# A change to a kernel

A Trainium2 kernel in Tile. Each change is traced through the code before it is run; then its result is given, and at the end why.

## The inputs

The reference program's inputs, by name, type and shape:

~~~text
x: float32 [4, 1024, 1024]
fside_BxSxS_0: float32 [4, 1024, 1024]
cond_512: float32 [4, 256]
L0_cond_w: float32 [1024]
L0_cond_u: float32 [1024]
L0_ffn_weight: float32 [1024, 1024]
L0_ffn_bias: float32 [1024]
~~~

## The kernel

This version passes the check below.

~~~python
from contextlib import ExitStack
import math
import concourse.bass as bass
import concourse.tile as tile
from concourse import mybir
from concourse.masks import make_identity
from concourse._compat import with_exitstack
F32 = mybir.dt.float32
F32R = mybir.dt.float32r
AF = mybir.ActivationFunctionType
ALU = mybir.AluOpType
AX = mybir.AxisListType
E30 = math.exp(30.0)
G_MIN = 2.0**-40
F32_MAX = 3.4028234663852886e38
@with_exitstack
def kernel_body(
    ctx: ExitStack,
    tc: tile.TileContext,
    x: bass.AP,
    kv: bass.AP,
    time_emb: bass.AP,
    w: bass.AP,
    u: bass.AP,
    weight: bass.AP,
    bias: bass.AP,
    out: bass.AP,
):
    nc = tc.nc
    P = 128
    B, T, C = x.shape
    TD = time_emb.shape[1]
    NT = T // P
    NC = C // P
    H = 512
    NH = T // H
    PER = H // P
    const = ctx.enter_context(tc.tile_pool(name="const", bufs=1))
    gpool = ctx.enter_context(tc.tile_pool(name="gpool", bufs=3 * NC))
    rows = ctx.enter_context(tc.tile_pool(name="rows", bufs=2))
    gate_rows = ctx.enter_context(tc.tile_pool(name="gate_rows", bufs=3))
    resid = ctx.enter_context(tc.tile_pool(name="resid", bufs=2))
    work = ctx.enter_context(tc.tile_pool(name="work", bufs=2))
    eu_pool = ctx.enter_context(tc.tile_pool(name="eu_pool", bufs=3))
    own = ctx.enter_context(tc.tile_pool(name="own", bufs=2))
    den_pool = ctx.enter_context(tc.tile_pool(name="den_pool", bufs=3))
    num_pool = ctx.enter_context(tc.tile_pool(name="num_pool", bufs=3))
    ps_c = ctx.enter_context(tc.tile_pool(name="ps_c", bufs=1, space=bass.MemoryType.PSUM))
    ps_k = ctx.enter_context(tc.tile_pool(name="ps_k", bufs=1, space=bass.MemoryType.PSUM))
    ps_g = ctx.enter_context(tc.tile_pool(name="ps_g", bufs=1, space=bass.MemoryType.PSUM))
    ps_o = ctx.enter_context(tc.tile_pool(name="ps_o", bufs=2, space=bass.MemoryType.PSUM))
    ps_t = ctx.enter_context(tc.tile_pool(name="ps_t", bufs=1, space=bass.MemoryType.PSUM))
    k_rows = {}
    sg_rows = {}
    x_res = {}
    x_pairs = {}
    k_ps = {}
    sg_ps = {}
    dens = {}
    nums = {}
    eus = {}
    euks = {}
    gated = {}
    inits = {}
    prods = {}
    z_sb = {}
    turned = {}
    w_rows = {}
    def log_exp_tables():
        nc.scalar.preload_act_table_set("natural_log_exp_and_others")
    def column_block(t, g):
        b, cc = divmod(g, NC)
        return t[b, :, cc * P : (cc + 1) * P].rearrange("(n p) c -> p n c", p=P)
    def load_k(g):
        t = rows.tile([P, NT, P], F32, tag="k_rows", name=f"k_rows_{g}")
        nc.sync.dma_start(out=t, in_=column_block(kv, g))
        k_rows[g] = t
    def load_gate(g):
        t = gate_rows.tile([P, NT, P], F32, tag="sg_rows", name=f"sg_rows_{g}")
        nc.sync.dma_start(out=t, in_=column_block(x, g))
        sg_rows[g] = t
    def act_gate(g):
        nc.scalar.activation(sg_rows[g], sg_rows[g], AF.Sigmoid)
    def group(q):
        b, r = divmod(q, NH * NC)
        h, oc = divmod(r, NC)
        return b, h, oc
    def pair_of(t, q):
        b, h, oc = group(q)
        return t[b, h * H : (h + 1) * H, oc * P : (oc + 2) * P].rearrange(
            "(n p) c -> p n c", p=P
        )
    def hold(q, t):
        x_pairs[q] = t
        x_res[q], x_res[q + 1] = t[:, :, :P], t[:, :, P:]
    def stage(q):
        t = resid.tile([P, PER, 2 * P], F32, tag="x_res", name=f"staged_{q}")
        hold(q, t)
    def store(q):
        nc.sync.dma_start(out=pair_of(out, q), in_=x_pairs[q])
    def add_x(b, n):
        rows = slice(n * P, (n + 1) * P)
        nc.gpsimd.dma_start(
            out=out[b, rows, :], in_=x[b, rows, :], accum_op=ALU.add, max_dma_last_dim=8192
        )
    def column(tag, *shape):
        return const.tile([P, *shape], F32, tag=tag, name=tag)
    ident = column("ident", P)
    make_identity(nc, ident)
    setup = own.tile([P, T], F32, tag="euk", name="setup")
    wub_rows = setup[: 3 * NC, :P]
    ones = setup[:B, P : 2 * P]
    emb = setup[:B, 2 * P : 2 * P + TD]
    tf_col = const.tile([B, 1], F32, tag="tf_col", name="tf_col")
    tf_diag = const.tile([B, B], F32, tag="tf_diag", name="tf_diag")
    wub = column("wub", 3, NC)
    bias_col = wub[:, 2, :]
    half = column("half", B)
    neg_s = column("neg_s", B)
    ew = column("ew", NC)
    dec0 = column("dec0", NC)
    decay = column("decay", B, NC)
    gain = column("gain", B, NC)
    inv_g = column("inv_g", B, NC)
    ln_g = column("ln_g", B, NC)
    u_g = column("u_g", B, NC)
    top = column("top", B, NC)
    floor = column("floor", B, NC)
    bank = ps_c.tile([P, H], F32, tag="bank", name="bank")
    decay_ps = bank[:, : B * NC].rearrange("p (b n) -> p b n", n=NC)
    edge = column("edge", B, NC)
    def scalars_of_batches():
        nc.vector.memset(ones, 1.0)
        nc.vector.tensor_reduce(tf_col, emb, AX.X, ALU.add)
        nc.scalar.activation(tf_col, tf_col, AF.Sigmoid)
        log_exp_tables()
        nc.vector.tensor_scalar(tf_diag, ident[:B, :B], tf_col, None, ALU.mult)
        tf = ps_t.tile([P, B], F32, tag="turned", name="tf")
        nc.tensor.matmul(tf, ones, tf_diag, start=True, stop=True)
        return tf
    def scalars_of_channels():
        wub_ps = ps_g.tile([P, T], F32, tag="sgT", name="wub_ps")
        nc.tensor.transpose(wub_ps[:, : 3 * NC], wub_rows, ident[: 3 * NC, : 3 * NC])
        nc.vector.tensor_copy(wub, wub_ps[:, : 3 * NC].rearrange("p (i n) -> p i n", n=NC))
        nc.scalar.activation(ew, wub[:, 0, :], AF.Exp)
        nc.scalar.activation(dec0, ew, AF.Exp, scale=-1.0)
    def over_batches(t):
        return t.unsqueeze(1).to_broadcast([P, B, NC])
    def scalars_of_both(tf):
        nc.vector.tensor_scalar(half, tf, 0.5, 0.5, ALU.mult, ALU.add)
        nc.vector.tensor_mul(
            decay, over_batches(dec0), half.unsqueeze(2).to_broadcast([P, B, NC])
        )
        nc.vector.tensor_scalar(gain, decay, -1.0, 1.0, ALU.mult, ALU.add)
        nc.vector.scalar_tensor_tensor(gain, decay, 1.0, gain, ALU.add, ALU.mult)
        nc.vector.tensor_scalar(gain, gain, G_MIN, None, ALU.max)
        nc.scalar.activation(ln_g, gain, AF.Ln)
        nc.vector.tensor_copy(decay_ps, decay)
        nc.vector.reciprocal(inv_g, gain)
        nc.vector.tensor_sub(u_g, over_batches(wub[:, 1, :]), ln_g)
        nc.vector.tensor_scalar(top, inv_g, E30, None, ALU.mult)
        nc.vector.tensor_mul(edge, decay, inv_g)
    def scalars_needed_late(tf):
        nc.vector.tensor_scalar(floor, inv_g, 1e-8, None, ALU.mult)
        nc.vector.tensor_scalar(neg_s, tf, -0.2, -0.8, ALU.mult, ALU.add)
        nc.vector.tensor_scalar(neg_s, neg_s, 1.0 / C, None, ALU.mult)
    wT = const.tile([P, NC, C], F32R, tag="wT", name="wT")
    alpha = const.tile([P, NC], F32, tag="alpha", name="alpha")
    out_scale = column("out_scale", B, NC)
    shift = const.tile([P, 1], F32, tag="shift", name="shift")
    def load_weight(oc):
        wr = resid.tile([P, C], F32, tag="x_res", name=f"w_rows_{oc}")
        nc.sync.dma_start(out=wr, in_=weight[oc * P : (oc + 1) * P, :])
        w_rows[oc] = wr
    def prepare_weight(oc):
        wr = w_rows[oc]
        for h in range(NC // PER):
            tr = ps_o.tile([P, PER, P], F32, tag="po", name=f"wtr_{oc}_{h}")
            for j in range(PER):
                ic = h * PER + j
                nc.tensor.transpose(tr[:, j, :], wr[:, ic * P : (ic + 1) * P], ident)
            nc.scalar.activation(
                wT[:, h * PER : (h + 1) * PER, oc * P : (oc + 1) * P],
                tr,
                AF.Sign,
                scale=2.0**100,
                bias=shift,
            )
        nc.scalar.activation(wr, wr, AF.Abs, accum_out=alpha[:, oc : oc + 1])
    def out_scales():
        for b in range(B):
            nc.scalar.activation(
                out_scale[:, b, :], alpha, AF.Copy, scale=neg_s[:, b : b + 1]
            )
    def pe_transpose_k(g):
        kT = ps_k.tile([P, T], F32, tag="kT", name=f"kT_{g}")
        for s in range(NT):
            nc.tensor.transpose(kT[:, s * P : (s + 1) * P], k_rows[g][:, s, :], ident)
        k_ps[g] = kT
    def pe_transpose_gate(g):
        t = ps_g.tile([P, T], F32, tag="sgT", name=f"sgT_{g}")
        for s in range(NT):
            nc.tensor.transpose(t[:, s * P : (s + 1) * P], sg_rows[g][:, s, :], ident)
        sg_ps[g] = t
    def act_exponentials(g):
        b, cc = divmod(g, NC)
        den = den_pool.tile([P, T], F32, tag="den", name=f"den_{g}")
        nc.scalar.activation(den, k_ps[g], AF.Exp)
        dens[g] = den
    def act_own_exponentials(g):
        b, cc = divmod(g, NC)
        eu = eu_pool.tile([P, T], F32, tag="eu", name=f"eu_{g}")
        nc.scalar.activation(eu, k_ps[g], AF.Exp, bias=u_g[:, b, cc : cc + 1])
        eus[g] = eu
    def pool_clamp(g):
        nc.gpsimd.tensor_scalar(dens[g], dens[g], E30, 0.0, ALU.min, ALU.max)
    def dve_numerator_terms(g):
        num = num_pool.tile([P, T], F32, tag="num", name=f"num_{g}")
        nc.vector.scalar_tensor_tensor(num, dens[g], E30, k_ps[g], ALU.min, ALU.mult)
        nums[g] = num
    def dve_own_terms(g):
        b, cc = divmod(g, NC)
        euk = own.tile([P, T], F32, tag="euk", name=f"euk_{g}")
        nc.vector.scalar_tensor_tensor(
            euk, eus[g], top[:, b, cc : cc + 1], k_ps[g], ALU.min, ALU.mult
        )
        euks[g] = euk
    def decay_row(g):
        b, cc = divmod(g, NC)
        return decay_ps[:, b, cc : cc + 1].to_broadcast([P, T])
    def forward(g, t):
        nc.vector.tensor_tensor_scan(t, decay_row(g), t, 0.0, ALU.mult, ALU.add)
    def act_edge(g, t, which):
        b, cc = divmod(g, NC)
        init = work.tile([P, 1], F32, tag=which, name=f"{which}_{g}")
        nc.scalar.activation(
            init, t[:, T - 1 :], AF.Copy, scale=edge[:, b, cc : cc + 1]
        )
        inits[g, which] = init
    def backward(g, t, which):
        back = t[:, ::-1]
        nc.vector.tensor_tensor_scan(
            back, decay_row(g), back, inits[g, which], ALU.mult, ALU.add
        )
    def dma_own_numerator(g):
        nc.gpsimd.dma_start(out=nums[g], in_=euks[g], accum_op=ALU.add)
    def dve_denominator(g, ts=slice(0, T)):
        b, cc = divmod(g, NC)
        nc.vector.scalar_tensor_tensor(
            dens[g][:, ts], eus[g][:, ts], top[:, b, cc : cc + 1], dens[g][:, ts],
            ALU.min, ALU.add,
        )
    def floor_den(g, ts=slice(0, T), engine=nc.gpsimd):
        b, cc = divmod(g, NC)
        engine.tensor_scalar(
            dens[g][:, ts], dens[g][:, ts], F32_MAX, floor[:, b, cc : cc + 1],
            ALU.min, ALU.max,
        )
    def act_log(g, ts=slice(0, T)):
        b, cc = divmod(g, NC)
        nc.scalar.activation(
            eus[g][:, ts], dens[g][:, ts], AF.Ln, scale=gain[:, b, cc : cc + 1]
        )
    def act_reciprocal(g, ts=slice(0, T)):
        b, cc = divmod(g, NC)
        rec = eus[g][:, ts]
        nc.scalar.activation(
            rec, rec, AF.Exp, scale=-1.0, bias=ln_g[:, b, cc : cc + 1]
        )
    def den_product(g, ts=slice(0, T), engine=nc.gpsimd):
        engine.tensor_mul(dens[g][:, ts], dens[g][:, ts], eus[g][:, ts])
    def num_product(g, ts=slice(0, T), engine=nc.gpsimd):
        engine.tensor_mul(nums[g][:, ts], nums[g][:, ts], eus[g][:, ts])
    def dve_newton_gate(g, ts=slice(0, T)):
        den = dens[g][:, ts]
        nc.vector.scalar_tensor_tensor(
            den, den, -2.0, sg_ps[g][:, ts], ALU.add, ALU.mult
        )
    def gated_product(g, ts=slice(0, T), engine=nc.gpsimd):
        engine.tensor_mul(nums[g][:, ts], dens[g][:, ts], nums[g][:, ts])
    def act_hi(g, h):
        t = gpool.tile([P, 2, H], F32R, tag="gated", name=f"gated_{g}_{h}")
        nc.scalar.copy(t[:, 0, :], nums[g][:, h * H : (h + 1) * H])
        gated[divmod(g, NC) + (h,)] = t
    def lo_part(g, h, engine=nc.gpsimd):
        t = gated[divmod(g, NC) + (h,)]
        engine.tensor_sub(
            t[:, 1, :], nums[g][:, h * H : (h + 1) * H], t[:, 0, :].bitcast(F32)
        )
    def pe_product(q, blocks):
        b, h, oc = group(q)
        if q not in prods:
            prods[q] = ps_o.tile([P, H], F32, tag="po", name=f"po_{q}")
        for cc in blocks:
            for i in range(2):
                nc.tensor.matmul(
                    prods[q],
                    wT[:, cc, oc * P : (oc + 1) * P],
                    gated[b, cc, h][:, i, :],
                    start=(cc == 0 and i == 0),
                    stop=(cc == NC - 1 and i == 1),
                )
    def act_scale(q):
        b, h, oc = group(q)
        one = slice(oc, oc + 1)
        z = work.tile([P, H], F32, tag="z", name=f"z_{q}")
        nc.scalar.activation(
            z, prods[q], AF.Identity, scale=out_scale[:, b, one], bias=bias_col[:, one]
        )
        z_sb[q] = z
    def pe_turn(q):
        t = ps_t.tile([P, PER, P], F32, tag="turned", name=f"turned_{q}")
        for s in range(PER):
            nc.tensor.transpose(t[:, s, :], z_sb[q][:, s * P : (s + 1) * P], ident)
        turned[q] = t
    wide = {}
    x_rows = {}
    last = B - 1
    def load_x_rows(n, pool, tag):
        t = pool.tile([P, C], F32, tag=tag, name=f"x_rows_{n}")
        nc.sync.dma_start(out=t, in_=x[last, n * P : (n + 1) * P, :])
        x_rows[n] = t
    def pe_spread(column_of, bank, part):
        for j in range(PER):
            oc = part * PER + j
            nc.tensor.matmul(
                bank[:, j * P : (j + 1) * P],
                column_of(oc).to_broadcast([P, P]),
                ident,
                start=True,
                stop=True,
            )
    def pe_wide_product(n, part, blocks):
        h, s = divmod(n, PER)
        for cc in blocks:
            for i in range(2):
                nc.tensor.matmul(
                    wide[n, part],
                    gated[last, cc, h][:, i, s * P : (s + 1) * P],
                    wT[:, cc, part * H : (part + 1) * H],
                    start=(cc == 0 and i == 0),
                    stop=(cc == NC - 1 and i == 1),
                )
    def dve_add_bias(n):
        nc.vector.tensor_add(x_rows[n], x_rows[n], bias_rows)
    def columns(part):
        return slice(part * H, (part + 1) * H)
    def leave_wide(n, part):
        t = work.tile([P, H], F32, tag="z", name=f"wide_{n}_{part}")
        nc.vector.tensor_mul(t, wide[n, part], alpha_rows[:, columns(part)])
        xs = x_rows[n][:, columns(part)]
        nc.vector.tensor_add(xs, xs, t)
    def store_wide(n, part):
        rows = out[last, n * P : (n + 1) * P, columns(part)]
        nc.sync.dma_start(out=rows, in_=x_rows[n][:, columns(part)])
    def finish_wide(n):
        dve_add_bias(n)
        nc.sync.dma_start(out=out[last, n * P : (n + 1) * P, :], in_=x_rows[n])
    def act_leave(q):
        if q % 2 == 0:
            stage(q)
        nc.scalar.copy(x_res[q], turned[q])
        if q % 2 == 1:
            store(q - 1)
    steps = B * NC
    lag = NC + 1
    front, back = range(NC // 2), range(NC // 2, NC)
    parts = {g: [[] for _ in range(5)] for g in range(steps)}
    for g in range(lag, steps - NC + 1):
        q = 2 * (g - lag)
        parts[g][:4] = [(q, front)], [(q, back)], [(q + 1, front)], [(q + 1, back)]
    q = 2 * NH * NC
    pieces = [(i, part) for i in range(q, q + NH * NC) for part in (front, back)]
    for i, piece in enumerate(pieces):
        g, part = divmod(i + 4, 5)
        parts[steps - NC + g][part] = [piece]
    g = steps - NC + 1
    parts[g][0] = [(q, range(NC // 2, NC - 1))]
    parts[g][1].insert(0, (q, range(NC - 1, NC)))
    adds = {g: [] for g in range(steps + 1)}
    for b in range(B - 1):
        for n in range(NT):
            adds[min((b + 1) * NC + NC - 1 + n, steps)].append((b, n))
    with tc.manual_schedule():
        load_k(0)
        nc.sync.dma_start(out=emb, in_=time_emb)
        for i, v in enumerate((w, u, bias)):
            nc.sync.dma_start(
                out=wub_rows[i * NC : (i + 1) * NC, :],
                in_=v.rearrange("(n c) -> n c", c=P),
            )
        load_k(1)
        load_gate(0)
        load_gate(1)
        load_weight(0)
        nc.vector.memset(shift, 2.0**-60)
        tf = scalars_of_batches()
        scalars_of_channels()
        pe_transpose_k(0)
        act_exponentials(0)
        scalars_of_both(tf)
        act_own_exponentials(0)
        dve_numerator_terms(0)
        fresh, ready, scaled, leaving = [], [], [], []
        def product(pieces):
            for q, blocks in pieces:
                pe_product(q, blocks)
                if blocks[-1] == NC - 1:
                    fresh.append(q)
        def done():
            while fresh:
                ready.append(fresh.pop(0))
        def scale():
            while ready:
                scaled.append(ready.pop(0))
                act_scale(scaled[-1])
        def turn():
            if scaled:
                leaving.append(scaled.pop(0))
                pe_turn(leaving[-1])
        def leave():
            if leaving:
                act_leave(leaving.pop(0))
        for g in range(steps):
            b, cc = divmod(g, NC)
            final = g == steps - 1
            if g + 2 < steps:
                load_k(g + 2)
                load_gate(g + 2)
            if g + 1 < NC:
                load_weight(g + 1)
            if g == NC:
                out_scales()
            if final:
                for n in range(2):
                    load_x_rows(n, rows, "k_rows")
                for n in range(2, 4):
                    load_x_rows(n, gate_rows, "sg_rows")
            if g > 0:
                dve_denominator(g - 1)
                dma_own_numerator(g - 1)
            for i in adds[g]:
                add_x(*i)
            scale()
            done()
            if g > 1:
                act_hi(g - 2, 0)
                act_hi(g - 2, 1)
            product(parts[g][0])
            turn()
            if g > 0:
                floor_den(g - 1)
                act_log(g - 1)
            pool_clamp(g)
            if g > 1:
                lo_part(g - 2, 0)
                lo_part(g - 2, 1)
            forward(g, nums[g])
            act_edge(g, nums[g], "edge_num")
            if g > 0:
                act_reciprocal(g - 1)
                den_product(g - 1)
            dve_own_terms(g)
            scale()
            done()
            leave()
            if b == 0:
                prepare_weight(cc)
            if not final:
                pe_transpose_k(g + 1)
                act_exponentials(g + 1)
                act_own_exponentials(g + 1)
            scale()
            product(parts[g][1])
            turn()
            if final:
                alpha_rows = den_pool.tile([P, C], F32, tag="den", name="alpha_rows")
                for part in range(2):
                    spread = ps_o.tile([P, H], F32, tag="po", name=f"spread_{part}")
                    pe_spread(
                        lambda oc: out_scale[:, last, oc : oc + 1], spread, part
                    )
                    nc.scalar.copy(alpha_rows[:, part * H : (part + 1) * H], spread)
                early = ps_k.tile([P, 2, H], F32, tag="kT", name="early_k")
                for part in range(2):
                    wide[0, part] = early[:, part, :]
                pe_wide_product(0, 0, range(NC - 2))
            if g == 0:
                scalars_needed_late(tf)
            backward(g, nums[g], "edge_num")
            if final:
                dma_own_numerator(g)
            if g > 0:
                num_product(g - 1)
            forward(g, dens[g])
            act_edge(g, dens[g], "edge_den")
            leave()
            done()
            scale()
            product(parts[g][2])
            if g > 0:
                dve_newton_gate(g - 1)
            if g > 0 and not final:
                gated_product(g - 1)
            gates = (g + 1, g + 2) if cc % 2 == 1 and not final else ()
            if g == 0:
                gates = (0, 1)
            for i in gates:
                act_gate(i)
            if gates:
                log_exp_tables()
            pe_transpose_gate(g)
            product(parts[g][3])
            turn()
            if parts[g][4]:
                done()
            product(parts[g][4])
            if final:
                pe_wide_product(0, 1, range(NC - 2))
            leave()
            backward(g, dens[g], "edge_den")
            if not final:
                dve_numerator_terms(g + 1)
        g = steps - 1
        bias_rows = own.tile([P, C], F32, tag="euk", name="bias_rows")
        nc.sync.dma_start(out=bias_rows, in_=bias.unsqueeze(0).to_broadcast([P, C]))
        load_x_rows(4, gate_rows, "sg_rows")
        halves = [slice(h * H, (h + 1) * H) for h in range(NH)]
        for i in adds[steps]:
            add_x(*i)
        for part in range(2):
            wide[1, part] = ps_o.tile([P, H], F32, tag="po", name=f"early_o_{part}")
            pe_wide_product(1, part, range(NC - 2))
        wide[2, 0] = ps_t.tile([P, H], F32, tag="turned", name="early_t")
        pe_wide_product(2, 0, range(NC - 2))
        wide[2, 1] = bank
        pe_wide_product(2, 1, range(NC - 2))
        for ts in halves:
            dve_denominator(g, ts)
        for ts in halves:
            floor_den(g, ts, nc.vector)
            act_log(g, ts)
        for ts in halves:
            act_reciprocal(g, ts)
        gated_product(g - 1, engine=nc.vector)
        for h in range(NH):
            act_hi(g - 1, h)
        for h, ts in enumerate(halves):
            den_product(g, ts, nc.vector)
            num_product(g, ts, nc.vector)
            dve_newton_gate(g, ts)
            gated_product(g, ts, nc.vector)
            act_hi(g, h)
            lo_part(g - 1, h, nc.vector)
            lo_part(g, h, nc.vector)
        for n in range(5, NT):
            load_x_rows(n, eu_pool, "eu")
        waiting = [(n, part) for n in range(3) for part in range(2)]
        for cc in (NC - 2, NC - 1):
            for i in waiting:
                pe_wide_product(*i, [cc])
        for i in waiting:
            leave_wide(*i)
        early = ps_g.tile([P, 2, H], F32, tag="sgT", name="early_g")
        for part in range(2):
            wide[3, part] = early[:, part, :]
            pe_wide_product(3, part, range(NC))
        for n in range(3):
            finish_wide(n)
        for part in range(2):
            leave_wide(3, part)
        finish_wide(3)
        for n in range(4, NT):
            dve_add_bias(n)
            for part in range(2):
                wide[n, part] = ps_o.tile([P, H], F32, tag="po", name=f"po_{n}_{part}")
                pe_wide_product(n, part, range(NC))
                leave_wide(n, part)
                store_wide(n, part)
_INS = [
    'x', 'fside_BxSxS_0', 'cond_512', 'L0_cond_w', 'L0_cond_u', 'L0_ffn_weight', 'L0_ffn_bias'
]
_OUTS = [((4, 1024, 1024), 'float32')]
def kernel(**inputs):
    import numpy as _np
    import concourse.bacc as _bacc
    import concourse.tile as _tile
    from concourse import mybir as _mybir
    from concourse.bass_utils import run_bass_kernel_spmd as _run
    nc = _bacc.Bacc("TRN2", target_bir_lowering=False, num_devices=1)
    arrays, args = {}, []
    for name in _INS:
        a = _np.ascontiguousarray(inputs[name])
        arrays[f"in_{name}_dram"] = a
        args.append(nc.dram_tensor(f"in_{name}_dram", a.shape, _mybir.dt.from_np(a.dtype), kind="ExternalInput").ap())
    for i, (shape, dtype) in enumerate(_OUTS):
        dt = _mybir.dt.from_np(_np.dtype(dtype))
        args.append(nc.dram_tensor(f"out_{i}_dram", shape, dt, kind="ExternalOutput").ap())
    with _tile.TileContext(nc) as tc:
        kernel_body(tc, *args)
    r = _run(nc, [arrays], core_ids=[0])
    got = tuple(r.results[0][f"out_{i}_dram"] for i in range(len(_OUTS)))
    return got[0]
~~~

## The check

Each version is built for the chip and then run in the instruction-level simulator with its race detector on. The run must end, and the outputs must be finite and agree with the reference within bounds. A version can fail by a data race, a semaphore race, a deadlock, NaN or inf, wrong values, a read of memory that it has not written, or a refusal by the build. The simulator fills memory that was never written with NaN and refuses most reads of bytes that still belong to an earlier tile. Tile gives a tile its slot at its first write; tiles of one tag take their slots in the order in which the code first writes them, while other ready work may be reordered; a deadlock over slots is found when the kernel is built. The race detector takes semaphore waits and drains, with what follows from them, as order. Queue order serves between TensorE's matmuls and transposes, except in the row-tile case below; on another engine it does not order a compute instruction's write after an earlier compute instruction's read, whatever the distance. It also counts as data races, when nothing orders them, two engines on one PSUM bank and 32-partition quadrant, reads included; two matmuls from different row tiles of one tiling mode into one bank and quadrant; and two Pool instructions in which different Q7 cores both read or both write the same 16 partitions, the cores being counted from each operand's start partition. A wait on an engine's compute instruction covers its earlier compute instructions. Most reads of SBUF or PSUM bytes last written under another tensor's name are refused, padding included.

## Change 1, to the kernel above

~~~diff
--- before.py
+++ after.py
@@ -320,18 +320,30 @@
         t = pool.tile([P, C], F32, tag=tag, name=f"x_rows_{n}")
         nc.sync.dma_start(out=t, in_=x[last, n * P : (n + 1) * P, :])
         x_rows[n] = t
-    def pe_spread(column_of, bank, part):
-        for j in range(PER):
-            oc = part * PER + j
-            nc.tensor.matmul(
-                bank[:, j * P : (j + 1) * P],
-                column_of(oc).to_broadcast([P, P]),
-                ident,
-                start=True,
-                stop=True,
-            )
+    alpha_dram = nc.dram_tensor("alpha_of_last", (C,), F32, kind="Internal").ap()
+    def store_alpha():
+        nc.sync.dma_start(
+            out=alpha_dram.rearrange("(n p) -> p n", p=P), in_=out_scale[:, last, :]
+        )
+    def load_along_rows(pool, tag, name, values):
+        t = pool.tile([P, C], F32, tag=tag, name=name)
+        nc.sync.dma_start(out=t, in_=values.unsqueeze(0).to_broadcast([P, C]))
+        return t
+    def open_wide(n, part):
+        if n == 2:
+            wide[2, 0] = ps_t.tile([P, H], F32, tag="turned", name="wide_t")
+            wide[2, 1] = bank
+        elif n in (0, 3):
+            pool, tag = (ps_k, "kT") if n == 0 else (ps_g, "sgT")
+            t = pool.tile([P, 2, H], F32, tag=tag, name=f"wide_{n}")
+            wide[n, 0], wide[n, 1] = t[:, 0, :], t[:, 1, :]
+        else:
+            t = ps_o.tile([P, H], F32, tag="po", name=f"wide_{n}_{part}")
+            wide[n, part] = t
     def pe_wide_product(n, part, blocks):
         h, s = divmod(n, PER)
+        if (n, part) not in wide:
+            open_wide(n, part)
         for cc in blocks:
             for i in range(2):
                 nc.tensor.matmul(
@@ -431,7 +443,9 @@
                 load_weight(g + 1)
             if g == NC:
                 out_scales()
+                store_alpha()
             if final:
+                alpha_rows = load_along_rows(den_pool, "den", "alpha_rows", alpha_dram)
                 for n in range(2):
                     load_x_rows(n, rows, "k_rows")
                 for n in range(2, 4):
@@ -447,7 +461,11 @@
                 act_hi(g - 2, 0)
                 act_hi(g - 2, 1)
             product(parts[g][0])
+            if final:
+                pe_wide_product(1, 0, range(NC - 3))
             turn()
+            if final:
+                pe_wide_product(0, 0, range(NC - 2))
             if g > 0:
                 floor_den(g - 1)
                 act_log(g - 1)
@@ -474,17 +492,8 @@
             product(parts[g][1])
             turn()
             if final:
-                alpha_rows = den_pool.tile([P, C], F32, tag="den", name="alpha_rows")
-                for part in range(2):
-                    spread = ps_o.tile([P, H], F32, tag="po", name=f"spread_{part}")
-                    pe_spread(
-                        lambda oc: out_scale[:, last, oc : oc + 1], spread, part
-                    )
-                    nc.scalar.copy(alpha_rows[:, part * H : (part + 1) * H], spread)
-                early = ps_k.tile([P, 2, H], F32, tag="kT", name="early_k")
-                for part in range(2):
-                    wide[0, part] = early[:, part, :]
-                pe_wide_product(0, 0, range(NC - 2))
+                pe_wide_product(1, 0, range(NC - 3, NC - 2))
+                pe_wide_product(1, 1, range(NC - 2))
             if g == 0:
                 scalars_needed_late(tf)
             backward(g, nums[g], "edge_num")
@@ -522,19 +531,13 @@
             if not final:
                 dve_numerator_terms(g + 1)
         g = steps - 1
-        bias_rows = own.tile([P, C], F32, tag="euk", name="bias_rows")
-        nc.sync.dma_start(out=bias_rows, in_=bias.unsqueeze(0).to_broadcast([P, C]))
+        bias_rows = load_along_rows(own, "euk", "bias_rows", bias)
         load_x_rows(4, gate_rows, "sg_rows")
         halves = [slice(h * H, (h + 1) * H) for h in range(NH)]
         for i in adds[steps]:
             add_x(*i)
         for part in range(2):
-            wide[1, part] = ps_o.tile([P, H], F32, tag="po", name=f"early_o_{part}")
-            pe_wide_product(1, part, range(NC - 2))
-        wide[2, 0] = ps_t.tile([P, H], F32, tag="turned", name="early_t")
-        pe_wide_product(2, 0, range(NC - 2))
-        wide[2, 1] = bank
-        pe_wide_product(2, 1, range(NC - 2))
+            pe_wide_product(2, part, range(NC - 2))
         for ts in halves:
             dve_denominator(g, ts)
         for ts in halves:
@@ -561,9 +564,7 @@
                 pe_wide_product(*i, [cc])
         for i in waiting:
             leave_wide(*i)
-        early = ps_g.tile([P, 2, H], F32, tag="sgT", name="early_g")
         for part in range(2):
-            wide[3, part] = early[:, part, :]
             pe_wide_product(3, part, range(NC))
         for n in range(3):
             finish_wide(n)
@@ -573,7 +574,6 @@
         for n in range(4, NT):
             dve_add_bias(n)
             for part in range(2):
-                wide[n, part] = ps_o.tile([P, H], F32, tag="po", name=f"po_{n}_{part}")
                 pe_wide_product(n, part, range(NC))
                 leave_wide(n, part)
                 store_wide(n, part)
~~~

### Trace

**Step 1. The diff, hunk by hunk.**
- Hunk 1: `pe_spread` goes. New are the DRAM tensor `alpha_of_last`, `store_alpha`, `load_along_rows` and `open_wide`. `pe_wide_product` now opens its own PSUM tile (tags `kT`, `po`, `turned`, `sgT`, or `bank`).
- Hunk 2: `store_alpha()` is called at g == NC. At the final step `alpha_rows` is loaded from DRAM into tag `den`.
- Hunk 3: in the final step, after `product(parts[g][0])`, `pe_wide_product(1, 0, range(NC - 3))` is added. After `turn()`, `pe_wide_product(0, 0, range(NC - 2))` is added.
- Hunk 4: the spread block and the old place of wide(0,0) go. The rest of wide(1,0) and all of wide(1,1) up to block NC-3 come here.
- Hunk 5: `bias_rows` goes through the helper, wide(1,*) leaves the tail, and wide(2,*) is opened lazily.
- Hunks 6 and 7: explicit tiles for `wide[3,*]` and n >= 4 go.

**Step 2. Sizes.** B=4, NC=8, NT=8, H=512, PER=4, steps=32. The final step is g=31, last=3. Gated block cc of batch 3 comes from g = 24+cc. PSUM holds 1+2+2+2+1 = 8 banks, unchanged.

**Step 3. `alpha_rows` through DRAM.** `store_alpha` writes `out_scale[:, 3, :]`, [128,8], so DRAM element n*128+p receives channel n*128+p. The load broadcasts that row to 128 partitions, and column c of `alpha_rows` is the scale of channel c, as `leave_wide` needs. Is `out_scale` written by then? `prepare_weight(7)` runs at g=7 and `out_scales()` directly before the store at g=8. The load is issued 23 steps later on the same queue. Queue order is not completion order, by the Trainium skill's page "DMA: Bandwidth & Descriptors", so a completion wait is needed. Both operands name `alpha_dram`, from which Tile draws a read-after-write wait. The scattered 4-byte elements are slow, not illegal by anything printed.

**Step 4. Slot of `alpha_rows`.** Tag `den` has three slots, and den_29, den_30 and den_31 precede it. It takes the slot of den_29, whose last accessor is `gated_product(29)` in step 30. The slot is free in code order.

**Step 5. Slot of wide_1_0 in tag `po`, two slots.** Pieces: `divmod(i+4,5)` puts (46,front) in parts[30][2], (46,back) in parts[30][3], (47,front) in parts[30][4] and (47,back) in parts[31][0]. At step 30, `done()` before part 4 makes 46 ready, and step 31's first `scale()` issues `act_scale(46)`. wide_1_0 then takes po_46's slot after that read. po_47 sits in the other slot. No trouble.

**Step 6. Slot of wide_1_1.** After 47 is complete, the `done()` that follows `dve_own_terms(31)` makes it ready, the next `scale()` issues `act_scale(47)`, and `turn()` issues `pe_turn(47)`. wide_1_1 follows all of these and takes po_47's slot.

**Step 7. Slot of `wide_0` in tag `kT`, one slot.** Its first write is now ahead of `dve_own_terms(31)`, which still reads `k_ps[31]`. Does that close a cycle? The matmul must wait for the release of kT_31, hence for `dve_own_terms(31)`. On VectorE that instruction stands behind `dve_denominator(30)` and `forward(31, nums[31])`. Their inputs are eus, dens and nums made in step 30 or earlier. Its output euk_31 takes euk_29's slot, released by `dma_own_numerator(29)` in step 30. None of these needs a TensorE instruction behind `wide_0` or a Pool instruction behind it. VectorE work is ready while TensorE is held, so the graph has no cycle. The cost is a stall.

**Step 8. Operands of wide(1,0,range(5)).** Blocks cc=0..4 are g=24..28. `act_hi(28,0)` and `lo_part(28,0)` were both issued in step 30. Both halves `[:, 0, :]` and `[:, 1, :]` are written before the read.

**Step 9. Operands of wide(0,0,range(6)).** Blocks cc=0..5, with the last at g=29. In step 31, g-2 = 29. The code order there is:
- `act_hi(g - 2, 0)` allocates gated_29_0 and writes `t[:, 0, :]`.
- `product(parts[g][0])`, wide(1,0), `turn()`.
- `pe_wide_product(0, 0, range(NC - 2))`.
- `floor_den`, `act_log`, `pool_clamp(g)`.
- `lo_part(g - 2, 0)` writes `t[:, 1, :]`.

For cc=5, i=0 the matmul reads `gated[3, 5, 0][:, 0, 0:128]`, which is written. For i=1 it reads `gated[3, 5, 0][:, 1, 0:128]`. Who writes that half before? Only `lo_part(29, 0)` does, and it stands later in the code.

**Step 10. Could dependency tracking repair the order?** Tile derives edges from code order. The read comes first, so `lo_part(29,0)` receives a write-after-read edge on the matmul and no edge the other way. The matmul therefore certainly runs before the low part exists. That edge does not turn step 7 into a cycle, because `dve_own_terms(31)` does not wait for `lo_part`. The two accesses are ordered, so this is not a race.

**Step 11. What the bytes hold.** Tag `gated` has 24 slots, and gated_29_0 is the 59th tile of the tag, so its slot has been used before. The second half still carries the low part of an earlier gated tile. A read of it under the name gated_29_0 is a read of bytes belonging to another tile. Before the change the same product followed `lo_part` in step 31, with `range(NC - 2)` covering exactly g=29. The bound stayed while the call moved up; wide(1,0) at almost the same place was cut to `NC - 3`.

**Step 12. Remaining places.** The later calls wide(1,0,[5]) and wide(1,1,range(6)) stand behind `lo_part(29,*)`. wide(0,1) does too. wide_2_0 in `turned` follows `act_leave(47)`. `bank` is written after `backward(31, dens[31])` has read the decays, and Tile orders the pair. `wide_3` follows the last reader of sgT_31, `dve_newton_gate(31)`. The `start` flag falls on cc=0, i=0 of each bank once, and splitting wide(1,0) keeps its group unbroken in its own bank. `bias_rows` is unchanged in effect.

**Step 13. Weighing.** The one certain fault is step 9: the matmul for cc=5, i=1 reads the low half of gated_29_0 before its only writer. It holds on every schedule. The slot inversion of step 7 could become a build deadlock only if work were held to global code order, which the stated rules do not impose. Were the read let through, wrong sums would follow, but the refusal of the read is met first. The forecast is a refused read of stale bytes.

Verdict before the run: it reads memory that it has not written, or goes out of bounds (chance of passing: 4 in 100).

### Result

The version read memory that it had not written, or went out of bounds.

~~~text
RuntimeError: Attempt to read data for sbuf tensor gated_29_0_3257 (id: 421) accessed memory that's potentially conflicting with
  - gated_18_0_1974 (line 282, id: 272)
~~~

## Trying a fix

Step 9 found it: `pe_wide_product(0, 0, range(NC - 2))` reads the low half of gated_29_0_3257 (id 421) before `lo_part(29, 0)`; gated_18_0_1974 (line 282, id 272) is the earlier tile on those bytes. Block NC-3 has to follow `lo_part`, while blocks 0 to 4 may stay early.

~~~diff
--- before.py
+++ after.py
@@ -466,5 +466,5 @@
             turn()
             if final:
-                pe_wide_product(0, 0, range(NC - 2))
+                pe_wide_product(0, 0, range(NC - 3))
             if g > 0:
                 floor_den(g - 1)
@@ -493,4 +493,5 @@
             turn()
             if final:
+                pe_wide_product(0, 0, range(NC - 3, NC - 2))
                 pe_wide_product(1, 0, range(NC - 3, NC - 2))
                 pe_wide_product(1, 1, range(NC - 2))
~~~

The early call now reads g = 24 to 28, whose two halves were written by step 30. Block 5 follows both `lo_part(29, ...)` calls, and its group still starts once and ends at block 7. No tile or byte is added. The build already accepted the early claim of `kT`. What remains is a hidden fault, most likely the wait between the store and the load of `alpha_dram`, which is judged small. Chance of passing: 88 in 100.

The patched version passed the check.

The pass confirms the cause and the split: blocks 0 to 4 of wide(0,0) stay early, and block 5 now stands behind `lo_part(29, 0)`. That cures the fault and gives up only the early start of block 5. The wait on `alpha_dram` that the forecast doubted raised no race in this run; the DRAM route was not tested alone, and the patched version was not run on a chip.

## Why change 1 failed

The rule comes from the code and the check: each half of a tile must be written under that tile's name before a plain matmul reads it. Before the change, the product over all six blocks stood after `product(parts[g][1])`, behind both `lo_part` calls of the step. On a chip the product would by the code add a stale low part in place of the right one, an error whose size was not measured.

The trace in hindsight. Step 9 decided it, by listing the order of step 31 and asking who writes `[:, 1, :]` for i = 1; steps 10 and 11 hold as well, and the message puts a name to the earlier tile that step 11 left general. The doubt in steps 7 and 13 about a slot deadlock through `kT` is settled: the build went through, and the patched version, which still opens `wide_0` ahead of `dve_own_terms(31)`, passed. It also keeps the DRAM route for `alpha_rows` of steps 3 and 4, so that route passes in the simulator.

To carry over. When a matmul is moved earlier in a software-pipelined loop, work out the newest block its range reaches and check that every half of that tile, here both the high and the low part, already has its writer above the new place. A neighbouring call whose range was shortened, such as `range(NC - 3)`, shows which bound the move needed.
